# A change to a kernel

A Trainium2 kernel in raw Bass. Each change is traced through the code before it is run; then its result is given, and at the end why.

## The inputs

From the reference program:

~~~python
kernel_name = 'mk_macaron_d1_jaxref_r8_b5c540'
~~~

The reference program's inputs, by name, type and shape:

~~~text
L0_attn_hidden_states: float32 [2, 1024, 128]
L0_attn_in_proj_w: float32 [128, 512]
L0_attn_conv_w: float32 [256, 4]
L0_attn_conv_b: float32 [256]
L0_attn_x_proj_w: float32 [256, 96]
L0_attn_dt_proj_w: float32 [64, 256]
L0_attn_dt_bias: float32 [256]
L0_attn_A_log: float32 [256, 16]
L0_attn_D_param: float32 [256]
L0_attn_out_proj_w: float32 [256, 128]
L0_ffn_Wg: float32 [128, 8]
L0_ffn_bg: float32 [8]
L0_ffn_W1: float32 [8, 128, 512]
L0_ffn_b1: float32 [8, 512]
L0_ffn_W2: float32 [8, 512, 128]
L0_ffn_b2: float32 [8, 128]
L0_ffn_gamma: float32 [128]
L0_ffn_beta: float32 [128]
~~~

## The kernel

This version passes the check below. Parts that the changes do not touch are left out, as marked.

~~~python
from contextlib import ExitStack
import concourse.bass as bass
from concourse import mybir
F32 = mybir.dt.float32
F32R = mybir.dt.float32r
ALU = mybir.AluOpType
ACT = mybir.ActivationFunctionType
AX = mybir.AxisListType.X
P = 128
CT = 256
TT = CT // P
LAG = 4
EPS_LN = 1e-5
EPS_GATE = 1e-8
# ... lines 15 to 20 stand in the diff
A1, A0 = 1.267423698171514, 1.1272198435930603
B1, B0 = -0.7712079220645582, 2.0020421682902847
def wait(eng, sem, value):
    if isinstance(value, int) and value <= 0:
        return
    eng.wait_ge(sem, value)
def macaron(nc, hidden, in_w, conv_w, conv_b, xp_w, dt_w, dt_b, a_log, d_par, out_w,
            Wg, bg, W1, b1, W2, b2, gamma, beta, cw_dram, out):
    NB, L, D = hidden.shape
    E, _, DFF = W1.shape
    M = DFF // P
    DI = in_w.shape[1] // 2
    H = DI // P
    NS = a_log.shape[1]
    KC = conv_w.shape[1]
    R = dt_w.shape[0]
# ... lines 37 to 43 left out
    ROWS = NB1 + 3 * H
    with ExitStack() as ctx:
        def sb(name, shape, dt=F32):
            return ctx.enter_context(nc.sbuf_tensor(name, shape, dt))
        def sem(name):
            return ctx.enter_context(nc.semaphore(name))
# ... lines 50 to 58 left out
        xp_sb = sb("xp_sb", [P, H, R + 2 * NS])
        dtw_sb = sb("dtw_sb", [R, DI])
        wout_sb = sb("wout_sb", [P, H, D])
        b2_sb = sb("b2_sb", [E, D])
        gamma_h = sb("gamma_h", [P, D])
        beta_h = sb("beta_h", [P, D])
        bg_sb = sb("bg_sb", [P, E])
        cols = sb("cols", [P, ROWS])
        convw_sb = sb("convw_sb", [P, H, KC])
# ... lines 68 to 74 stand in the diff
        convb_col = cols[:, NB1:NB1 + H]
        dtb_col = cols[:, NB1 + H:NB1 + 2 * H]
        dpar_col = cols[:, NB1 + 2 * H:ROWS]
        xs = sb("xs", [P, NT, D])
        hid = sb("hid", [P, E * M, 2 * CT])
        rows = hid[0:ROWS, E + 2, 0:P]
        cwB = sb("cwB", [P, E, 2 * CT])
        cwT = sb("cwT", [E, 2 * CT])
# ... lines 83 to 98 left out
        sh = sb("sh", [P, 2 * TT, E])
        ex = sb("ex", [P, 2 * TT, E])
        num = lg2
        cw = sb("cw", [P, 2 * TT, E])
        eq = sb("eq", [P, 2 * TT, E])
# ... lines 104 to 118 left out
        xpad = sb("xpad", [P, H, KC - 1 + CT])
        halo = sb("halo", [P, 2, H, KC - 1])
        u = sb("u", [P, H, CT])
        zs_next = sb("zs_next", [P, H, CT])
        z_tanh, x_tanh = gated[:, 0], gated[:, 1]
        zs = sb("zs", [P, H, CT])
        dt_low = flat(xm[:, :, :])[0:R]
        bc = sb("bc", [4 * NS, CT], F32R)
        dt = sb("dt", [P, H, CT])
        dtu = sb("dtu", [P, H, CT])
        decay = sb("decay", [P, NSLOT, H, CT])
        drive = sb("drive", [P, 2, H, CT])
        state = sb("state", [P, 2, H, CT])
        seen = sb("seen", [P, 2, H, CT])
        y_acc = sb("y_acc", [P, H, CT])
        carry = sb("carry", [P, 2, H, NS])
        carry_new = sb("carry_new", [P, H, NS])
# ... lines 136 to 140 left out
        f_bank = ctx.enter_context(nc.psum_tensor("f_bank", [P, 512], F32))
        m_bank = ctx.enter_context(nc.psum_tensor("m_bank", [P, 512], F32))
# ... lines 143 to 151 left out
        split_made = sem("split_made")
        cols_turned = sem("cols_turned")
        cols_made = sem("cols_made")
        a_exp = sem("a_exp")
        scaled = sem("scaled")
        ln_f = sem("ln_f")
        rstd_f = sem("rstd_f")
        x_turned = sem("x_turned")
# ... lines 160 to 170 stand in the diff
        acc_added = sem("acc_added")
        out_turned = sem("out_turned")
        ln_o = sem("ln_o")
        rstd_o = sem("rstd_o")
        affine = sem("affine")
        ffn1_added = sem("ffn1_added")
        ffn2_added = sem("ffn2_added")
        stored = sem("stored")
# ... lines 179 to 184 left out
        xpad_made = sem("xpad_made")
        halo_set = sem("halo_set")
        z_read = sem("z_read")
        conv = sem("conv")
        x_tanhed = sem("x_tanhed")
        silu = sem("silu")
        xdbl_made = sem("xdbl_made")
        xdbl_read = sem("xdbl_read")
        dt_made = sem("dt_made")
        dt_read = sem("dt_read")
        sp_act = sem("sp_act")
        sp_dve = sem("sp_dve")
        begun = sem("begun")
        bc_spread = sem("bc_spread")
        decay_made = sem("decay_made")
        drive_made = sem("drive_made")
        scanned = sem("scanned")
        seen_made = sem("seen_made")
        y_added = sem("y_added")
        carry_kept = sem("carry_kept")
        carry_moved = sem("carry_moved")
        y_gated = sem("y_gated")
        mamba_made = sem("mamba_made")
        mamba_added = sem("mamba_added")
# ... lines 209 to 217 stand in the diff
            if not isinstance(k, int):
                return True, True
            return 0 <= k < CHUNKS, LAG <= k < UNITS
        def span(k):
            f1, f2 = parts(k)
            return (0 if f1 else TT), (2 * TT if f2 else TT)
        def chunk_ok(c):
            return not isinstance(c, int) or 0 <= c < CHUNKS
        def unit_ok(k):
            return not isinstance(k, int) or 0 <= k < UNITS
# ... lines 228 to 240 left out
        def bc_wide(n, half):
            return bc_bank[n % BB][:, half * CT:(half + 1) * CT].rearrange(
                "p (a t) -> p a t", a=1).to_broadcast([P, H, CT])
        block = ctx.enter_context(nc.Block())
        @block.sync
        def _(sp):
            for b in range(NB):
                for r in range(TT):
                    dst = xs[:, :, :].rearrange("p (q b r) d -> p q b r d", b=NB, r=TT)[:, :, b, r]
                    src = hidden[b].rearrange("(q r p) d -> p q r d", p=P, r=TT)[:, :, r]
                    sp.dma_start(dst, src).then_inc(ld_x, 16)
            sp.dma_start(rows[0:NB1, :], b1.rearrange("e (m p) -> (e m) p", p=P)).then_inc(ld_vec, 16)
            for i, v in enumerate((conv_b, dt_b, d_par)):
                sp.dma_start(rows[NB1 + H * i:NB1 + H * i + H, :],
                             v.rearrange("(h p) -> h p", p=P)).then_inc(ld_vec, 16)
            sp.dma_start(bg_sb[:, :], bg.rearrange("(a e) -> a e", a=1).to_broadcast([P, E])).then_inc(ld_vec, 16)
            sp.dma_start(hid[:, E, 0:E], Wg).then_inc(ld_vec, 16)
            for e in range(E):
                sp.dma_start(hid[:, e, :], W1[e]).then_inc(ld_w1[e], 16)
            sp.dma_start(hid[:, E + 1, 0:2 * DI], in_w).then_inc(ld_mamba, 16)
            sp.dma_start(xp_sb[:, :, :], xp_w.rearrange("(h p) n -> p h n", p=P)).then_inc(ld_mamba, 16)
            sp.dma_start(dtw_sb[:, :], dt_w).then_inc(ld_mamba, 16)
            sp.dma_start(wout_sb[:, :, :], out_w.rearrange("(h p) n -> p h n", p=P)).then_inc(ld_mamba, 16)
            def gates(k):
                t0, t1 = span(k)
                c0, c1 = t0 * P, t1 * P
                wait(sp, cwT_made, k + 1)
# ... lines 268 to 275 stand in the diff
                    c = NB * q + b
                    dst, src = rows_out[:, TT * q:TT * q + TT, :], xs[:, TT * c:TT * c + TT, :]
                else:
                    to = sp.snap(TT * q)
                    at = sp.snap(TT * NB * q + TT * b)
                    dst, src = rows_out[:, bass.ds(to, TT), :], xs[:, bass.ds(at, TT), :]
                sp.wait_ge(ffn2_added, NB * q + b + 1)
                sp.dma_start(dst, src).then_inc(stored, 16)
            for k in range(LAG + 1):
                gates(k)
            with sp.Fori(0, (CHUNKS - LAG - 1) // NB) as q:
# ... lines 287 to 290 left out
                if c + LAG + 1 < UNITS:
                    gates(c + LAG + 1)
                store(c // NB, c % NB)
            sp.wait_ge(stored, 16 * CHUNKS)
        @block.gpsimd
        def _(pool):
            g = nc.gpsimd
            g.memset(ident[:, :], 0.0).then_inc(pool_setup, 1)
# ... lines 299 to 305 stand in the diff
            g.memset(halo[:, :, :, :], 0.0)
            g.memset(carry[:, :, :, :], 0.0).then_inc(pool_setup, 1)
            pool.wait_ge(pool_setup, 2)
            def rstd_unit(k, ve, rs, needed, done):
# ... lines 310 to 319 stand in the diff
                    wait(pool, carry_moved, 2 * c)
                    pool.wait_ge(begun, 2 * c + 1)
                else:
                    pool.wait_ge(y_added, NS * c + n)
                g.tensor_tensor(flat(y_acc[:, :, :]), flat(y_acc[:, :, :]), flat(seen[:, n % 2]),
                                ALU.add).then_inc(y_added, 1)
                g.tensor_copy(carry_new[:, :, n:n + 1], state[:, n % 2, :, CT - 1:CT]).then_inc(carry_kept, 1)
            def add_expert(k, e):
                t0, t1 = span(k)
                c0, c1 = t0 * P, t1 * P
                pool.wait_ge(gate_done, E * k + e + 1)
                if e == 1:
                    wait(pool, out_turned, k)
                    g.tensor_tensor(acc[:, c0:c1], gated[:, 0, c0:c1], gated[:, 1, c0:c1], ALU.add).then_inc(acc_added, 1)
                else:
                    pool.wait_ge(acc_added, ADDS * k + e - 1)
                    g.tensor_tensor(acc[:, c0:c1], acc[:, c0:c1], gated[:, e % 2, c0:c1], ALU.add).then_inc(acc_added, 1)
            def out_affine(k):
                t0, t1 = span(k)
                pool.wait_ge(ln_o, 4 * k + 4)
                if k_is0(k):
                    pool.wait_ge(scaled, 2)
                gb = gamma_h[:, :].rearrange("p (a d) -> p a d", a=1).to_broadcast([P, t1 - t0, D])
                bb = beta_h[:, :].rearrange("p (a d) -> p a d", a=1).to_broadcast([P, t1 - t0, D])
                g.tensor_tensor(on[:, t0:t1], on[:, t0:t1], gb, ALU.mult).then_inc(affine, 1)
                pool.wait_ge(affine, 2 * k + 1)
                g.tensor_tensor(on[:, t0:t1], on[:, t0:t1], bb, ALU.add).then_inc(affine, 1)
            def k_is0(k):
                return isinstance(k, int) and k == 0
# ... lines 349 to 361 stand in the diff
                        pool.wait_ge(ln_m, 4 * c1 + 3)
                        g.tensor_tensor(m_rs[:, :], m_ve[:, :], mhalf[:, 0:TT], ALU.pow).then_inc(rstd_m, 1)
                    if e >= 1 and unit_ok(k):
                        add_expert(k, e)
                    if chunk_ok(c2):
                        for n in N_OF[e]:
                            if n >= 1:
                                add_state(c2, n - 1)
# ... lines 370 to 376 stand in the diff
            v = nc.vector
            for e in range(E):
                last = v.memset(rank[:, :, e:e + 1], float(E - e))
            last.then_inc(consts_made, 1)
            n_split = [0]
            def split(hi, lo, src):
                v.tensor_copy(hi, src).then_inc(split_made, 1)
                n_split[0] += 1
                dve.wait_ge(split_made, n_split[0])
                v.tensor_tensor(lo, src, hi.bitcast(F32), ALU.subtract).then_inc(split_made, 1)
# ... lines 387 to 389 left out
            def ln_stats(src, tiles, st, done, count):
                carry_wait()
                for j in tiles:
                    last = v.bn_stats(st[:, j, :], src(j))
# ... lines 394 to 396 left out
            def ln_moments(tiles, st, mv, ve, done, count):
# ... lines 398 to 401 left out
                t0, t1 = tiles[0], tiles[-1] + 1
                v.tensor_scalar(ve[:, t0:t1], mv[:, t0:t1, 1:2].rearrange("p a b -> p (a b)"), EPS_LN, None,
                                ALU.add).then_inc(done, 1)
            def ln_apply(src, dst, tiles, mv, rs, done):
                for j in tiles:
                    last = v.tensor_scalar(dst[:, j, :], src(j), mv[:, j, 0:1], rs[:, j:j + 1],
                                           ALU.subtract, ALU.mult)
                last.then_inc(done, 1)
            def pre_norm(k):
                tiles = range(*span(k))
                if isinstance(k, int) and k == 0:
                    dve.wait_ge(ld_x, 16 * NB * TT)
                if parts(k)[1]:
                    wait(dve, mamba_added, k - LAG + 1)
                ln_stats(lambda j: x_tile(k, j), tiles, f_st, ln_f, 4 * k)
                ln_moments(tiles, f_st, f_mv, f_ve, ln_f, 4 * k)
            def pre_apply(k):
                tiles = range(*span(k))
                dve.wait_ge(rstd_f, k + 1)
                wait(dve, x_turned, k)
                ln_apply(lambda j: x_tile(k, j), xn, tiles, f_mv, f_rs, ln_f)
            def pre_split(k):
                t0, t1 = span(k)
                c0, c1 = t0 * P, t1 * P
                dve.wait_ge(x_turned, k + 1)
                wait(dve, work_full, WORK * (k - 1) + E * M)
                if isinstance(k, int) and k == 0:
                    v.tensor_copy(x_hi[:, c0:c1], f_bank[:, c0:c1]).then_inc(x_split, 1)
                dve.wait_ge(x_split, 2 * k + 1)
                v.tensor_tensor(x_lo[:, c0:c1], f_bank[:, c0:c1], x_hi[:, c0:c1].bitcast(F32),
                                ALU.subtract).then_inc(x_split, 1)
            def router(k, i):
                t0, t1 = span(k)
                nt = t1 - t0
                cut = slice(t0, t1)
                def wide(t):
                    return t[:, cut].rearrange("p (a b) -> p a b", b=1).to_broadcast([P, nt, E])
                if i == 0:
                    dve.wait_ge(logits_made, k + 1)
                    bgw = bg_sb[:, :].rearrange("p (a e) -> p a e", a=1).to_broadcast([P, nt, E])
                    made = v.tensor_tensor(lg[:, cut], f_bank[:, t0 * E:t1 * E].rearrange("p (a e) -> p a e", e=E),
                                           bgw, ALU.add)
                    made.then_inc(route, 1)
                    return
                dve.wait_ge(route, ROUTE * k + i)
# ... lines 447 to 453 stand in the diff
                elif i == 4:
                    made = v.tensor_tensor(eq[:, cut], eq[:, cut], rank[:, cut], ALU.mult)
                elif i == 5:
                    made = v.tensor_reduce(best[:, cut], eq[:, cut], AX, ALU.max)
                elif i == 6:
                    made = v.tensor_tensor(first[:, cut], eq[:, cut], wide(best), ALU.is_equal)
                elif i == 7:
                    made = v.scalar_tensor_tensor(lg2[:, cut], first[:, cut], FAR, lg[:, cut], ALU.mult, ALU.add)
                elif i == 8:
                    made = v.tensor_reduce(top[:, cut], lg2[:, cut], AX, ALU.max)
                elif i == 9:
                    made = v.tensor_tensor(eq[:, cut], lg2[:, cut], wide(top), ALU.is_equal)
                elif i == 10:
                    made = v.tensor_tensor(eq[:, cut], eq[:, cut], rank[:, cut], ALU.mult)
                elif i == 11:
                    made = v.tensor_reduce(best[:, cut], eq[:, cut], AX, ALU.max)
                elif i == 12:
                    made = v.tensor_tensor(both[:, cut], eq[:, cut], wide(best), ALU.is_equal)
# ... lines 472 to 486 stand in the diff
                    made = v.tensor_tensor(cw[:, cut], num[:, cut], wide(den), ALU.mult)
                made.then_inc(route, 1)
            def cw_copy(k):
                t0, t1 = span(k)
                c0, c1 = t0 * P, t1 * P
                dve.wait_ge(cw_turned, k + 1)
                wait(dve, cw_stored, 16 * k)
                wait(dve, out_turned, k)
                v.tensor_copy(cwT[:, c0:c1], f_bank[0:E, c0:c1]).then_inc(cwT_made, 1)
            def gate(k, e):
# ... lines 497 to 504 stand in the diff
            def out_norm(k):
                tiles = range(*span(k))
                dve.wait_ge(out_turned, k + 1)
                ln_stats(lambda j: f_bank[:, j * D:(j + 1) * D], tiles, o_st, ln_o, 4 * k)
                ln_moments(tiles, o_st, o_mv, o_ve, ln_o, 4 * k)
            def out_apply(k):
                tiles = range(*span(k))
                dve.wait_ge(rstd_o, k + 1)
                ln_apply(lambda j: f_bank[:, j * D:(j + 1) * D], on, tiles, o_mv, o_rs, ln_o)
            def out_add(k):
                f1, f2 = parts(k)
                dve.wait_ge(affine, 2 * k + 2)
                if f1:
                    v.tensor_tensor(x_chunk(k), x_chunk(k), on[:, 0:TT], ALU.add).then_inc(ffn1_added, 1)
                if f2:
                    v.tensor_tensor(x_chunk(k - LAG), x_chunk(k - LAG), on[:, TT:2 * TT], ALU.add).then_inc(ffn2_added, 1)
# ... lines 521 to 526 left out
            def m_apply(c):
                dve.wait_ge(rstd_m, c + 1)
                wait(dve, dt_made, c)
                ln_apply(m_tile(c), xm, range(TT), m_mv, m_rs, ln_m)
            def m_split(c):
                dve.wait_ge(xm_turned, c + 1)
                wait(dve, inz_made, c)
                dve.wait_ge(xm_split, 2 * c + 1)
                v.tensor_tensor(xm_lo[:, :], m_bank[:, 0:CT], xm_hi[:, :].bitcast(F32), ALU.subtract).then_inc(xm_split, 1)
            def m_halo(c):
                dve.wait_ge(xpad_made, c + 1)
                v.tensor_copy(xpad[:, :, 0:KC - 1], halo[:, 0]).then_inc(halo_set, 1)
                dve.wait_ge(halo_set, 3 * c + 1)
                v.tensor_copy(halo[:, 0], halo[:, 1]).then_inc(halo_set, 1)
                dve.wait_ge(halo_set, 3 * c + 2)
                v.tensor_copy(halo[:, 1], xpad[:, :, CT:CT + KC - 1]).then_inc(halo_set, 1)
            def m_carry(c):
                dve.wait_ge(carry_kept, NS * c + NS)
                v.tensor_copy(carry[:, 0], carry[:, 1]).then_inc(carry_moved, 1)
# ... lines 546 to 565 stand in the diff
                if of_z:
                    dve.wait_ge(z_read, 2 * c + 2)
                else:
                    dve.wait_ge(x_tanhed, c + 1)
# ... lines 570 to 580 stand in the diff
            def m_softplus(c):
                base = [SPD * c]
                def step(ins):
                    ins.then_inc(sp_dve, 1)
                    base[0] = base[0] + 1
                    dve.wait_ge(sp_dve, base[0])
                dve.wait_ge(sp_act, SPA * c + 2)
                step(v.scalar_tensor_tensor(flat(sp_s4), flat(sp_tanh), 1.0, flat(sp_exp), ALU.add, ALU.mult))
                dve.wait_ge(sp_act, SPA * c + 4)
                step(v.tensor_scalar(flat(sp_b), flat(sp_b), LEAD / 4, B0 * LEAD / 4, ALU.mult, ALU.add))
                dve.wait_ge(sp_act, SPA * c + 5)
                step(v.scalar_tensor_tensor(flat(sp_b), flat(sp_a), A0, flat(sp_b), ALU.add, ALU.mult))
                step(v.tensor_tensor(flat(sp_b), flat(sp_b), flat(sp_s4), ALU.mult))
                dve.wait_ge(dt_read, 2 * c + 2)
                wait(dve, decay_made, NS * c)
                step(v.tensor_tensor(flat(dt[:, :, :]), flat(sp_b), flat(sp_pos), ALU.add))
                v.tensor_tensor(flat(dtu[:, :, :]), flat(dt[:, :, :]), flat(u[:, :, :]), ALU.mult).then_inc(sp_dve, 1)
            def m_state(c, n, routes=()):
                if n < NS:
                    dve.wait_ge(bc_spread, NS * c + n + 1)
                    if n == 0:
                        dve.wait_ge(sp_dve, SPD * c + SPD)
                    if n >= 2:
                        dve.wait_ge(scanned, NS * c + n - 1)
                    v.tensor_tensor(drive[:, n % 2], dtu[:, :, :], bc_wide(n, 0), ALU.mult).then_inc(drive_made, 1)
                for step in routes[0:1]:
                    router(*step)
                if n >= 1:
                    dve.wait_ge(scanned, NS * c + n)
                    wait(dve, y_added, NS * c + n - 2)
                    v.tensor_tensor(seen[:, (n - 1) % 2], state[:, (n - 1) % 2], bc_wide(n - 1, 1),
                                    ALU.mult).then_inc(seen_made, 1)
                for step in routes[1:2]:
                    router(*step)
                if n < NS:
                    dve.wait_ge(drive_made, NS * c + n + 1)
                    dve.wait_ge(decay_made, NS * c + n + 1)
                    wait(dve, carry_kept, NS * c + n - 1)
                    if n >= 2:
                        dve.wait_ge(seen_made, NS * c + n - 1)
                    if n == 0:
                        wait(dve, carry_moved, 2 * c)
                    for h in range(H):
                        last = v.tensor_tensor_scan(state[:, n % 2, h], decay[:, n % NSLOT, h], drive[:, n % 2, h],
                                                    carry[:, 0, h, n:n + 1], ALU.mult, ALU.add)
                        if h == 0:
                            for step in routes[2:3]:
                                router(*step)
                    last.then_inc(scanned, 1)
                for step in routes[3:]:
                    router(*step)
            def m_gate(c):
                dve.wait_ge(y_added, NS * c + NS)
                dve.wait_ge(begun, 2 * c + 2)
                v.tensor_tensor(flat(y_acc[:, :, :]), flat(y_acc[:, :, :]), flat(zs[:, :, :]), ALU.mult).then_inc(y_gated, 1)
            def m_add(c):
                dve.wait_ge(mamba_made, c + 1)
                v.tensor_tensor(x_chunk(c), x_chunk(c), m_bank[:, 0:TT * D].rearrange("p (a d) -> p a d", d=D),
                                ALU.add).then_inc(mamba_added, 1)
            dve.wait_ge(ld_vec, 16 * 6)
            split(wg_hi[:, :], wg_lo[:, :], hid[:, E, 0:E])
            pre_norm(0)
            dve.wait_ge(consts_made, 1)
            dve.wait_ge(pool_setup, 2)
            pre_apply(0)
            for e in range(2):
# ... lines 647 to 653 stand in the diff
                split(w1_hi[:, e], w1_lo[:, e], hid[:, e, :])
            dve.wait_ge(ld_mamba, 16 * 8)
            split(win_hi[:, :], win_lo[:, :], hid[:, E + 1, 0:2 * DI])
            dve.wait_ge(cols_turned, 1)
            v.tensor_copy(cols[:, :], m_bank[:, 0:ROWS]).then_inc(cols_made, 1)
            dve.wait_ge(cols_made, 1)
            v.tensor_scalar(convb_col, convb_col, 0.5, None, ALU.mult)
            v.tensor_scalar(flat(convw_sb[:, :, :]), flat(convw_sb[:, :, :]), 0.5, None, ALU.mult)
            v.tensor_scalar(gamma_h[:, :], gamma_h[:, :], 0.5, None, ALU.mult).then_inc(scaled, 1)
            v.tensor_scalar(beta_h[:, :], beta_h[:, :], 0.5, None, ALU.mult).then_inc(scaled, 1)
            dve.wait_ge(ident_made, 1)
            v.tensor_copy(pick[0:2 * NS, :], ident[0:2 * NS, 0:2 * NS])
# ... lines 666 to 679 stand in the diff
                            m_silu(c2, False)
                        if e == 6:
                            m_xdbl(c2)
                    if chunk_ok(c3):
                        m_state(c3, N_A + e, state_routes)
                    else:
                        for step in state_routes:
                            router(*step)
                    if e == 0 and chunk_ok(c2):
                        m_halo(c2)
                        m_conv(c2, other_routes)
                    else:
                        if e == 2 and chunk_ok(c2):
                            m_silu(c2, True)
                        for step in other_routes:
# ... lines 695 to 701 stand in the diff
                for e in range(E):
                    if unit_ok(k):
                        gate(k, e)
                    if e == 0 and chunk_ok(c3):
                        m_gate(c3)
                    if e == 0 and chunk_ok(c1):
                        m_norm(c1)
                    if e == 0 and chunk_ok(c2):
                        m_softplus(c2)
# ... lines 711 to 717 left out
                    if unit_ok(k + 1):
# ... lines 719 to 724 left out
                    if chunk_ok(c2):
                        for n in N_OF[e]:
                            m_state(c2, n)
            over_units(dve, body)
        @block.scalar
        def _(act):
            s = nc.scalar
            act.dma_start(gamma_h[:, :], gamma.rearrange("(a e) -> a e", a=1).to_broadcast([P, D])).then_inc(ld_mamba, 16)
            act.dma_start(beta_h[:, :], beta.rearrange("(a e) -> a e", a=1).to_broadcast([P, D])).then_inc(ld_mamba, 16)
            act.dma_start(a_neg[:, :, :], a_log.rearrange("(h p) n -> p h n", p=P)).then_inc(ld_mamba, 16)
            act.dma_start(convw_sb[:, :, :], conv_w.rearrange("(h p) n -> p h n", p=P)).then_inc(ld_mamba, 16)
# ... lines 736 to 739 left out
            s.activation(flat(a_neg[:, :, :]), flat(a_neg[:, :, :]), ACT.Exp).then_inc(a_exp, 1)
            act.wait_ge(cols_made, 1)
            def gelu(k, e, m):
                t0, t1 = span(k)
                c0, c1 = t0 * P, t1 * P
                i = e * M + m
                act.wait_ge(work_full, WORK * k + i + 1)
                if isinstance(k, int) and k == 0 and i == 0:
# ... lines 748 to 759 stand in the diff
                s.activation(flat(zs_next[:, :, :]), m_bank[:, :], ACT.Copy, scale=0.5).then_inc(z_read, 1)
                wait(act, acc_added, ADDS * (c + 2))
                s.activation(z_tanh, m_bank[:, :], ACT.Tanh, scale=0.5).then_inc(z_read, 1)
# ... lines 763 to 768 stand in the diff
                    act.wait_ge(pool_setup, 2)
                wait(act, scanned, NS * c)
                wait(act, seen_made, NS * c)
                wait(act, carry_kept, NS * c)
                for h in range(H):
                    src = m_bank[:, h * CT:(h + 1) * CT]
                    last = s.activation(sp_abs[:, h], src, ACT.Abs, bias=dtb_col[:, h:h + 1])
                last.then_inc(dt_read, 1)
                for h in range(H):
                    src = m_bank[:, h * CT:(h + 1) * CT]
                    last = s.activation(sp_pos[:, h], src, ACT.Relu, bias=dtb_col[:, h:h + 1])
                last.then_inc(dt_read, 1)
            def m_softplus(c):
                act.wait_ge(dt_read, 2 * c + 1)
                s.activation(flat(sp_exp), flat(sp_abs), ACT.Exp, scale=-1.0).then_inc(sp_act, 1)
                s.activation(flat(sp_tanh), flat(sp_abs), ACT.Tanh, scale=0.5, bias=sp_bias[:, 0:1]).then_inc(sp_act, 1)
                act.wait_ge(sp_dve, SPD * c + 1)
                s.activation(flat(sp_sq), flat(sp_s4), ACT.Square, scale=0.25).then_inc(sp_act, 1)
                act.wait_ge(sp_act, SPA * c + 3)
                s.activation(flat(sp_b), flat(sp_sq), ACT.Square, bias=sp_bias[:, 2:3]).then_inc(sp_act, 1)
                s.activation(flat(sp_a), flat(sp_sq), ACT.Square, bias=sp_bias[:, 1:2]).then_inc(sp_act, 1)
            def m_begin(c):
                wait(act, mamba_made, c)
                for h in range(H):
                    last = s.activation(y_acc[:, h], u[:, h], ACT.Copy, scale=dpar_col[:, h:h + 1])
                last.then_inc(begun, 1)
                s.activation(flat(zs[:, :, :]), flat(zs_next[:, :, :]), ACT.Copy).then_inc(begun, 1)
            def x_high(k):
                t0, t1 = span(k)
                c0, c1 = t0 * P, t1 * P
                act.wait_ge(x_turned, k + 1)
                wait(act, work_full, WORK * (k - 1) + E * M)
                s.activation(x_hi[:, c0:c1], f_bank[:, c0:c1], ACT.Copy).then_inc(x_split, 1)
            def m_high(c):
                act.wait_ge(xm_turned, c + 1)
                wait(act, inz_made, c)
                s.activation(xm_hi[:, :], m_bank[:, 0:CT], ACT.Copy).then_inc(xm_split, 1)
            def decays(c, n):
                if n == 0:
                    act.wait_ge(sp_dve, SPD * c + SPD - 1)
                wait(act, scanned, NS * c + n - NSLOT + 1)
                for h in range(H):
                    last = s.activation(decay[:, n % NSLOT, h], dt[:, h], ACT.Exp, scale=a_neg[:, h, n:n + 1])
                last.then_inc(decay_made, 1)
            def body(k):
                c1, c2 = k - 1, k - 2
                for e in range(E):
# ... lines 816 to 824 stand in the diff
                            m_pre(c2)
                if chunk_ok(c2):
                    m_softplus(c2)
                    for n in range(2):
                        decays(c2, n)
                    m_begin(c2)
                    for n in range(2, N_HIGH):
                        decays(c2, n)
                if chunk_ok(c1):
                    m_high(c1)
                if chunk_ok(c2):
                    for n in range(N_HIGH, N_X):
                        decays(c2, n)
                if unit_ok(k + 1):
                    x_high(k + 1)
                if chunk_ok(c2):
                    for n in range(N_X, NS):
                        decays(c2, n)
# ... lines 843 to 846 left out
        def _(pe):
# ... lines 848 to 854 left out
            def turn_x(k):
                pe.wait_ge(ln_f, 4 * k + 4)
                wait(pe, cwT_made, k)
                for j in range(*span(k)):
                    last = t.transpose(f_bank[:, j * P:(j + 1) * P], xn[:, j, :], ident[:, :])
                last.then_inc(x_turned, 1)
            def logits(k):
                pe.wait_ge(x_split, 2 * k + 2)
                for j in range(*span(k)):
# ... lines 864 to 869 left out
            def turn_cw(k):
                pe.wait_ge(route, ROUTE * k + ROUTE)
                wait(pe, ln_o, 4 * k)
                for j in range(*span(k)):
                    last = t.transpose(f_bank[0:E, j * P:(j + 1) * P], cw[:, j, :], ident[:, :])
                last.then_inc(cw_turned, 1)
            def w1(k, e, m):
                t0, t1 = span(k)
                c0, c1 = t0 * P, t1 * P
# ... lines 879 to 881 left out
                if i < WB:
                    wait(pe, gate_done, E * (k - 1) + last_use(E, i) + 1)
                else:
                    pe.wait_ge(gelu_done, E * M * k + i - WB + 1)
                cut = slice(m * P, (m + 1) * P)
                three(work[i % WB][:, c0:c1], w1_hi[:, e, cut], w1_lo[:, e, cut],
                      x_hi[:, c0:c1], x_lo[:, c0:c1]).then_inc(work_full, 1)
            def w2_(k, e):
                t0, t1 = span(k)
                c0, c1 = t0 * P, t1 * P
# ... lines 892 to 897 left out
                for m in range(M):
                    last = t.matmul(work[e % WB][:, c0:c1], w2[:, e, m, :], hid[:, e * M + m, c0:c1],
                                    start=m == 0, stop=m == M - 1)
                last.then_inc(work_full, 1)
            def turn_out(k):
                pe.wait_ge(acc_added, ADDS * k + ADDS)
                if unit_ok(k + 1):
                    pe.wait_ge(route, ROUTE * (k + 1) + 1)
                for j in range(*span(k)):
# ... lines 907 to 909 left out
                last.then_inc(out_turned, 1)
            def turn_xm(c):
                pe.wait_ge(ln_m, 4 * c + 4)
                wait(pe, mamba_added, c - 1)
                for j in range(TT):
                    last = t.transpose(m_bank[:, j * P:(j + 1) * P], xm[:, j, :], ident[:, :])
                last.then_inc(xm_turned, 1)
# ... lines 917 to 923 stand in the diff
                                 xm_hi[:, :], xm_lo[:, :])
                last.then_inc(done, 1)
            def x_proj(c):
                pe.wait_ge(silu, 2 * c + 2)
                pe.wait_ge(z_read, 2 * c + 2)
                for h in range(H):
                    last = t.matmul(m_bank[0:R + 2 * NS, 0:CT], xp_sb[:, h, :], u[:, h, :], start=h == 0, stop=h == H - 1)
                last.then_inc(xdbl_made, 1)
            def dt_proj(c):
                pe.wait_ge(xdbl_read, 3 * c + 3)
                for h in range(H):
                    last = t.matmul(m_bank[:, h * CT:(h + 1) * CT], dtw_sb[:, h * P:(h + 1) * P], dt_low,
                                    start=True, stop=True)
                last.then_inc(dt_made, 1)
            def spread(c, n):
                pe.wait_ge(xdbl_read, 3 * c + 3)
                wait(pe, seen_made, NS * c + max(n - BB + 1, 0))
                bank = bc_bank[n % BB]
                for i, row in enumerate((n, NS + n)):
                    one = pick[:, row:row + 1].to_broadcast([4 * NS, P])
                    last = t.matmul(bank[:, i * CT:(i + 1) * CT], one, bc[:, :], start=True, stop=True)
                last.then_inc(bc_spread, 1)
            def out_proj(c):
# ... lines 947 to 949 left out
                for j in range(TT):
                    for h in range(H):
                        last = t.matmul(m_bank[:, j * D:(j + 1) * D], y_acc[:, h, j * P:(j + 1) * P], wout_sb[:, h, :],
                                        start=h == 0, stop=h == H - 1)
# ... lines 954 to 956 left out
            t.transpose(m_bank[:, 0:ROWS], rows, ident[0:ROWS, 0:ROWS]).then_inc(cols_turned, 1)
            turn_x(0)
            logits(0)
            def body(k):
                c1, c2, c3 = k - 1, k - 2, k - 3
                for e in range(E):
                    if unit_ok(k):
                        for m in range(M):
                            w1(k, e, m)
                    if chunk_ok(c3) and N_A + e < NS:
# ... lines 967 to 973 stand in the diff
                    if e == 0:
                        in_proj(c2, 1, inz_made)
                    if e == 5:
                        x_proj(c2)
                    if e == 7:
                        dt_proj(c2)
                for e in range(E):
                    if unit_ok(k):
# ... lines 982 to 984 left out
                    if chunk_ok(c2):
                        if e == 1:
                            pe.wait_ge(cols_made, 2)
                        for n in N_OF[e]:
                            spread(c2, n)
# ... lines 990 to 994 left out
                    if e == 5 and unit_ok(k + 1):
                        turn_x(k + 1)
                    if e == 7 and unit_ok(k + 1):
# ... lines 998 to 1018 left out
~~~

## The check

Each version is built for the chip and then run in the instruction-level simulator with its race detector on. The run must end, and the outputs must be finite and agree with the reference within bounds. A version can fail by a data race, a semaphore race, a deadlock, NaN or inf, wrong values, a read of memory that it has not written, or a refusal by the build. The simulator fills memory that was never written with NaN and refuses most reads of bytes that still belong to an earlier tile. The race detector takes semaphore waits and drains, with what follows from them, as order. Queue order serves between TensorE's matmuls and transposes, except in the row-tile case below; on another engine it does not order a compute instruction's write after an earlier compute instruction's read, whatever the distance. It also counts as data races, when nothing orders them, two engines on one PSUM bank and 32-partition quadrant, reads included; two matmuls from different row tiles of one tiling mode into one bank and quadrant; and two Pool instructions in which different Q7 cores both read or both write the same 16 partitions, the cores being counted from each operand's start partition. A wait on an engine's compute instruction covers its earlier compute instructions. Most reads of SBUF or PSUM bytes last written under another tensor's name are refused, padding included.

## Change 1, to the kernel above

~~~diff
--- before.py
+++ after.py
@@ -15,6 +15,7 @@
 FAR = -3.0e38
 NSLOT = 8
 WB = 3
+SPREAD = 2
 BB = 3
 HALF_LN2 = 0.34657359027997264
 LEAD = 0.28174657258139
@@ -68,7 +69,6 @@
         a_neg = sb("a_neg", [P, H, NS])
         ident = sb("ident", [P, P])
         pick = sb("pick", [2 * 2 * NS, 2 * NS], F32R)
-        euler = sb("euler", [P, 2 * TT, E])
         mhalf = sb("mhalf", [P, 2 * TT])
         rank = sb("rank", [P, 2 * TT, E])
         b1_col = cols[:, 0:NB1]
@@ -160,11 +160,11 @@
         x_split = sem("x_split")
         logits_made = sem("logits_made")
         route = sem("route")
-        powers = sem("powers")
+        tanhs = sem("tanhs")
         cw_turned = sem("cw_turned")
         cwT_made = sem("cwT_made")
         cw_stored = sem("cw_stored")
-        cw_spread = sem("cw_spread")
+        cw_spread = [sem(f"cw_spread_{i}") for i in range(E // SPREAD)]
         work_full = sem("work_full")
         gelu_done = sem("gelu_done")
         gate_done = sem("gate_done")
@@ -209,9 +209,9 @@
         N_OF = {0: [], 1: [], 2: [0], 3: [1], 4: [2, 3], 5: [4, 5], 6: [6, 7], 7: [8]}
         N_A = 9
         N_HIGH, N_X = 10, 14
-        ROUTE = 20
-        ROUTES = {0: range(10), 1: range(10, 14), 2: range(14, ROUTE)}
-        ROUTES.update({e: () for e in range(3, E)})
+        ROUTE = 23
+        ROUTES = {0: range(10), 1: range(10, 14), 2: range(14, 19), 3: range(19, ROUTE)}
+        ROUTES.update({e: () for e in range(4, E)})
         SPD = 6
         SPA = 5
         def parts(k):
@@ -268,8 +268,10 @@
                 sp.dma_start(cw_dram[:, c0:c1], cwT[:, c0:c1]).then_inc(cw_stored, 16)
                 wait(sp, gate_done, E * k)
                 sp.wait_ge(cw_stored, 16 * k + 16)
-                src = cw_dram[:, c0:c1].rearrange("(a e) c -> a e c", a=1).to_broadcast([P, E, c1 - c0])
-                sp.dma_start(cwB[:, :, c0:c1], src).then_inc(cw_spread, 16)
+                for i in range(E // SPREAD):
+                    e0, e1 = SPREAD * i, SPREAD * i + SPREAD
+                    src = cw_dram[e0:e1, c0:c1].rearrange("(a e) c -> a e c", a=1).to_broadcast([P, SPREAD, c1 - c0])
+                    sp.dma_start(cwB[:, e0:e1, c0:c1], src).then_inc(cw_spread[i], 16)
             def store(q, b):
                 rows_out = out[b].rearrange("(q p) d -> p q d", p=P)
                 if isinstance(q, int):
@@ -299,7 +301,6 @@
             pool.wait_ge(pool_setup, 1)
             g.affine_select(out=ident[:, :], in_=ident[:, :], compare_op=ALU.not_equal, fill=1.0, base=0,
                             pattern=[[-1, P]], channel_multiplier=1).then_inc(ident_made, 1)
-            g.memset(euler[:, :, :], 2.718281828459045)
             g.memset(mhalf[:, :], -0.5)
             for i, value in enumerate((HALF_LN2, A1, B1)):
                 g.memset(sp_bias[:, i:i + 1], value)
@@ -310,10 +311,6 @@
                 t0, t1 = span(k)
                 pool.wait_ge(needed, 4 * k + 3)
                 g.tensor_tensor(rs[:, t0:t1], ve[:, t0:t1], mhalf[:, t0:t1], ALU.pow).then_inc(done, 1)
-            def softmax_powers(k):
-                t0, t1 = span(k)
-                pool.wait_ge(route, ROUTE * k + 3)
-                g.tensor_tensor(ex[:, t0:t1], euler[:, t0:t1], sh[:, t0:t1], ALU.pow).then_inc(powers, 1)
             def add_state(c, n):
                 pool.wait_ge(seen_made, NS * c + n + 1)
                 if n == 0:
@@ -349,13 +346,11 @@
             def body(k):
                 c1, c2, c3 = k - 1, k - 2, k - 3
                 for e in range(E):
-                    if e == 0 and unit_ok(k) and not k_is0(k):
-                        softmax_powers(k)
                     if chunk_ok(c3):
                         add_state(c3, N_A + e - 1)
                     if e == 1 and unit_ok(k - 1):
                         rstd_unit(k - 1, o_ve, o_rs, ln_o, rstd_o)
-                    if e == 2 and unit_ok(k - 1):
+                    if e == 3 and unit_ok(k - 1):
                         out_affine(k - 1)
                 for e in range(E):
                     if e == 0 and chunk_ok(c1):
@@ -370,7 +365,6 @@
                     if e == 3 and unit_ok(k + 1):
                         rstd_unit(k + 1, f_ve, f_rs, ln_f, rstd_f)
             rstd_unit(0, f_ve, f_rs, ln_f, rstd_f)
-            softmax_powers(0)
             over_units(pool, body)
         @block.vector
         def _(dve):
@@ -447,7 +441,7 @@
                 if i == 1:
                     made = v.tensor_reduce(top[:, cut], lg[:, cut], AX, ALU.max)
                 elif i == 2:
-                    wait(dve, powers, k)
+                    wait(dve, tanhs, k)
                     made = v.tensor_tensor(sh[:, cut], lg[:, cut], wide(top), ALU.subtract)
                 elif i == 3:
                     made = v.tensor_tensor(eq[:, cut], lg[:, cut], wide(top), ALU.is_equal)
@@ -472,15 +466,21 @@
                 elif i == 13:
                     made = v.tensor_tensor(both[:, cut], both[:, cut], first[:, cut], ALU.add)
                 elif i == 14:
-                    dve.wait_ge(powers, k + 1)
+                    dve.wait_ge(tanhs, k + 1)
+                    made = v.tensor_scalar(eq[:, cut], ex[:, cut], -1.0, 1.0, ALU.mult, ALU.add)
+                elif i == 15:
+                    made = v.reciprocal(eq[:, cut], eq[:, cut])
+                elif i == 16:
+                    made = v.scalar_tensor_tensor(ex[:, cut], ex[:, cut], 1.0, eq[:, cut], ALU.add, ALU.mult)
+                elif i == 17:
                     made = v.tensor_tensor(num[:, cut], ex[:, cut], both[:, cut], ALU.mult)
-                elif i == 15:
+                elif i == 18:
                     made = v.tensor_reduce(whole[:, cut], ex[:, cut], AX, ALU.add)
-                elif i == 16:
+                elif i == 19:
                     made = v.tensor_reduce(den[:, cut], num[:, cut], AX, ALU.add)
-                elif i == 17:
+                elif i == 20:
                     made = v.scalar_tensor_tensor(den[:, cut], whole[:, cut], EPS_GATE, den[:, cut], ALU.mult, ALU.add)
-                elif i == 18:
+                elif i == 21:
                     made = v.reciprocal(den[:, cut], den[:, cut])
                 else:
                     wait(dve, cw_turned, k)
@@ -497,8 +497,8 @@
                 t0, t1 = span(k)
                 c0, c1 = t0 * P, t1 * P
                 dve.wait_ge(work_full, WORK * k + E * M + e + 1)
-                if e == 0:
-                    dve.wait_ge(cw_spread, 16 * k + 16)
+                if e % SPREAD == 0:
+                    dve.wait_ge(cw_spread[e // SPREAD], 16 * k + 16)
                 wait(dve, acc_added, ADDS * k + (max(1, e - 2) if e >= 2 else 0))
                 v.tensor_tensor(gated[:, e % 2, c0:c1], work[e % WB][:, c0:c1], cwB[:, e, c0:c1],
                                 ALU.mult).then_inc(gate_done, 1)
@@ -546,20 +546,15 @@
                 dve.wait_ge(carry_moved, 2 * c + 1)
                 v.tensor_copy(carry[:, 1], carry_new[:, :, :]).then_inc(carry_moved, 1)
             def m_conv(c, routes=()):
-                wait(dve, begun, 2 * c)
-                for h in range(H):
-                    last = v.tensor_scalar(u[:, h], xpad[:, h, 0:CT], convw_sb[:, h, 0:1],
-                                           convb_col[:, h:h + 1], ALU.mult, ALU.add)
-                last.then_inc(conv, 1)
-                for t in range(1, KC):
-                    for step in routes[2 * t - 2:2 * t - 1]:
+                for t in range(KC - 1):
+                    for step in routes[2 * t:2 * t + 1]:
                         router(*step)
-                    dve.wait_ge(conv, KC * c + t)
+                    dve.wait_ge(conv, KC * c + t + 1)
                     for h in range(H):
                         last = v.scalar_tensor_tensor(u[:, h], xpad[:, h, t:t + CT], convw_sb[:, h, t:t + 1],
                                                       u[:, h], ALU.mult, ALU.add)
                         if h == 0:
-                            for step in routes[2 * t - 1:2 * t]:
+                            for step in routes[2 * t + 1:2 * t + 2]:
                                 router(*step)
                     last.then_inc(conv, 1)
             def m_silu(c, of_z):
@@ -570,11 +565,6 @@
                 a = flat((zs_next if of_z else u)[:, :, :])
                 v.scalar_tensor_tensor(a, z_tanh if of_z else x_tanh, 1.0, a, ALU.add, ALU.mult).then_inc(silu, 1)
             def m_xdbl(c):
-                dve.wait_ge(xdbl_made, c + 1)
-                wait(dve, dt_made, c)
-                v.tensor_copy(dt_low, m_bank[0:R, 0:CT]).then_inc(xdbl_read, 1)
-                wait(dve, bc_spread, NS * c)
-                v.tensor_copy(bc[0:2 * NS, :], m_bank[R:R + 2 * NS, 0:CT]).then_inc(xdbl_read, 1)
                 dve.wait_ge(xdbl_read, 3 * c + 2)
                 v.tensor_tensor(bc[2 * NS:4 * NS, :], m_bank[R:R + 2 * NS, 0:CT],
                                 bc[0:2 * NS, :].bitcast(F32), ALU.subtract).then_inc(xdbl_read, 1)
@@ -647,7 +637,7 @@
                 dve.wait_ge(ld_w1[e], 16)
                 split(w1_hi[:, e], w1_lo[:, e], hid[:, e, :])
             pre_split(0)
-            for i in range(ROUTE):
+            for i in range(14):
                 router(0, i)
             for e in range(2, E):
                 dve.wait_ge(ld_w1[e], 16)
@@ -666,14 +656,14 @@
             v.tensor_copy(pick[2 * NS:4 * NS, :], ident[2 * NS:4 * NS, 2 * NS:4 * NS]).then_inc(cols_made, 1)
             dve.wait_ge(a_exp, 1)
             v.tensor_scalar(flat(a_neg[:, :, :]), flat(a_neg[:, :, :]), -1.0, None, ALU.mult).then_inc(cols_made, 1)
+            for i in range(14, ROUTE):
+                router(0, i)
             def body(k):
                 c1, c2, c3 = k - 1, k - 2, k - 3
                 for e in range(E):
                     routes = [(k, i) for i in ROUTES[e]] if unit_ok(k) and not (isinstance(k, int) and k == 0) else []
                     state_routes, other_routes = routes[:4], routes[4:]
-                    if e == 2 and unit_ok(k - 1):
-                        out_apply(k - 1)
-                    if e == 4 and unit_ok(k):
+                    if e == 5 and unit_ok(k):
                         cw_copy(k)
                     if chunk_ok(c2):
                         if e == 4:
@@ -695,7 +685,9 @@
                             router(*step)
                     if e == 1 and unit_ok(k - 1):
                         out_norm(k - 1)
-                    if e == 3 and unit_ok(k - 1):
+                    if e == 2 and unit_ok(k - 1):
+                        out_apply(k - 1)
+                    if e == 4 and unit_ok(k - 1):
                         out_add(k - 1)
                 if chunk_ok(c3):
                     m_carry(c3)
@@ -748,12 +740,21 @@
                     act.wait_ge(split_made, 2 * (E + 2))
                 s.activation(hid[:, i, c0:c1], work[i % WB][:, c0:c1], ACT.Gelu,
                              bias=b1_col[:, i:i + 1]).then_inc(gelu_done, 1)
+            def softmax_tanh(k):
+                t0, t1 = span(k)
+                act.wait_ge(route, ROUTE * k + 3)
+                s.activation(ex[:, t0:t1], sh[:, t0:t1], ACT.Tanh, scale=0.5).then_inc(tanhs, 1)
             def m_xin(c):
                 act.wait_ge(inx_made, c + 1)
                 wait(act, conv, KC * c)
                 wait(act, halo_set, 3 * c)
                 s.activation(xpad[:, :, KC - 1:], m_bank[:, :].rearrange("p (h t) -> p h t", h=H),
                              ACT.Copy).then_inc(xpad_made, 1)
+                wait(act, sp_dve, SPD * c)
+                for h in range(H):
+                    last = s.activation(u[:, h], m_bank[:, h * CT:(h + 1) * CT], ACT.Identity,
+                                        scale=convw_sb[:, h, KC - 1:KC], bias=convb_col[:, h:h + 1])
+                last.then_inc(conv, 1)
             def m_zin(c):
                 act.wait_ge(inz_made, c + 1)
                 wait(act, begun, 2 * c)
@@ -763,6 +764,11 @@
             def m_xtanh(c):
                 act.wait_ge(conv, KC * c + KC)
                 s.activation(x_tanh, flat(u[:, :, :]), ACT.Tanh).then_inc(x_tanhed, 1)
+            def m_xdbl(c):
+                act.wait_ge(xdbl_made, c + 1)
+                s.activation(dt_low, m_bank[0:R, 0:CT], ACT.Copy).then_inc(xdbl_read, 1)
+                wait(act, bc_spread, NS * c)
+                s.activation(bc[0:2 * NS, :], m_bank[R:R + 2 * NS, 0:CT], ACT.Copy).then_inc(xdbl_read, 1)
             def m_pre(c):
                 act.wait_ge(dt_made, c + 1)
                 if isinstance(c, int) and c == 0:
@@ -816,9 +822,13 @@
                     if unit_ok(k):
                         for m in range(M):
                             gelu(k, e, m)
+                    if e == 0 and unit_ok(k):
+                        softmax_tanh(k)
                     if chunk_ok(c2):
                         if e == 1:
                             m_zin(c2)
+                        if e == 6:
+                            m_xdbl(c2)
                         if e == 3:
                             m_xtanh(c2)
                         if e == 7:
@@ -917,7 +927,7 @@
             def in_proj(c, z, done):
                 pe.wait_ge(xm_split, 2 * c + 2)
                 if z:
-                    pe.wait_ge(xpad_made, c + 1)
+                    pe.wait_ge(conv, KC * c + 1)
                 for h in range(H):
                     at = z * DI + h * P
                     last = three(m_bank[:, h * CT:(h + 1) * CT], win_hi[:, at:at + P], win_lo[:, at:at + P],
@@ -967,7 +977,7 @@
                         spread(c3, N_A + e)
                     if e == 1 and unit_ok(k - 1):
                         turn_out(k - 1)
-                    if e == 3 and unit_ok(k):
+                    if e == 4 and unit_ok(k):
                         turn_cw(k)
                     if not chunk_ok(c2):
                         continue
~~~

### Trace

1. The hunks in order.
 - Constant `SPREAD = 2`; buffer `euler` dropped.
 - Semaphore `powers` becomes `tanhs`; `cw_spread` becomes a list of `E // SPREAD`.
 - `ROUTE` 20→23, with `ROUTES` over e = 0..3.
 - `gates`: one spread DMA becomes several slices of `cwB`.
 - Pool: euler memset and `softmax_powers` gone; `out_affine` moves e 2→3.
 - `router`: steps 14–16 are new, later steps renumbered. `gate` waits per slice.
 - `m_conv`: the last tap and the bias leave DVE. `m_xdbl`: two copies leave DVE.
 - DVE prologue: steps 14..22 of unit 0 come after the setup. `cw_copy` moves to e=5, `out_apply` to the end of e=2, `out_add` to e=4.
 - ACT: `softmax_tanh`, a write of `u` in `m_xin`, `m_xdbl`.
 - PE: `in_proj` z waits on `conv`; `turn_cw` moves to e=4.

2. Route arithmetic. With t = tanh(s/2), steps 14–16 give `eq = 1 - t`, then its reciprocal, then `(t + 1) * eq`, which is e^s. `sh = lg - top` is at most 0, so t lies in (-1, 0] and 1 - t in [1, 2]: no division by zero. The cancellation in 1 + t costs about 1e-7 absolute, beside a leading weight of 1. `eq` was last read at step 12 and `num = lg2` at step 9; each step waits `route >= ROUTE*k + i`, so the same-engine reads of earlier results are ordered.

3. Are `ex` and `sh` safe between ACT and DVE? ACT waits `ROUTE * k + 3`, met after step 2 writes `sh`. For unit k+1 that wait covers DVE's reads of `ex` at steps 17 and 18 of unit k. Step 2 waits `tanhs` k before overwriting `sh`; step 14 waits k+1. Both hazards are closed.

4. Can unit 0 hang? DVE runs steps 0..13, all splits (2·(E+2) increments), cols, pick and a_neg, and then waits `tanhs >= 1`. ACT reaches `softmax_tanh(0)` after the gelus of e=0, which need `split_made 2 * (E + 2)` and `cols_made 1`; DVE supplies both before that wait. PE's `w1(0, 0, m)` needs the e=0 split and `gelu_done`. No cycle.

5. A middle trip, body k. At e=0 DVE emits steps 0–9: four in `m_state(c3, 9)` and six in `m_conv`. If KC is 4, slots 2t and 2t+1 for t=0..2 cover those six, as the old indices did. ACT's tanh follows its e=0 gelus. At e=2 DVE does 14..18; at e=3, 19..22. `turn_cw` on PE at e=4 needs `route` 23(k+1) and `ln_o` 4k, the latter from `out_apply(k-1)` at the end of e=2. `cw_copy(k)` heads e=5. At e=4 DVE needs `spread(c3, 13)`, which PE issues before `turn_cw`, and `affine`, which Pool issues at e=3 after `add_state(c3, 11)`. Scan 13 needs `carry_kept` 16·c3+12 if NS is 16, and that is the very copy Pool has done by then. The chain runs forward.

6. `f_bank`: `turn_out(k-1)` writes, `out_norm` and `out_apply` read, `turn_cw(k)` waits `ln_o, 4 * k`, `cw_copy` reads, and `turn_x(k+1)` waits `cwT_made, k` at its own k. Moving the reads later leaves each PE write behind a wait. `on` is guarded by `affine, 2 * k + 2`.

7. Spread DMAs. Each slice has its own semaphore, one increment of 16 per unit. The Trainium skill's page on DMA says that only the full 16 means all data has landed and that transfers in flight sharing a semaphore can mislead; here slices never share one. `gate` waits at e = 0, 2, 4, 6 and odd e follow on DVE. Refilling `cwB` waits `gate_done, E * k`. The next write of `cw_dram` follows `cwT_made` of the next unit, which DVE issues after all gates of this one, hence after every slice. Closed.

8. The convolution. Tap KC-1 reads `xpad[KC-1 : KC-1+CT]`, exactly what `m_xin` writes from `m_bank`, so `Identity` with per-partition scale and bias gives the same term. The ScalarE page allows `[128,1]` pointer scale and bias. Are `convw_sb` and `convb_col` already halved? `inx_made` needs `xm_split` 2c+2, an increment of DVE's `m_split`, which comes after setup in DVE's stream; closed. Count: ACT gives 1, DVE KC-1, total KC; `m_xin(c)` first waits `conv, KC * c`, so increments cannot mix.

9. Does tap 0 see its halo? `m_halo` writes `xpad[:, :, 0:KC-1]` and DVE waits `halo_set, 3 * c + 1` before going on. Yes.

10. `u` is overwritten by ACT while ACT's own `m_begin(c-1)` read it; queue order does not serve, and DVE's old `wait(dve, begun, 2 * c)` is gone. What orders them? `sp_dve SPD*c` covers `dtu` and DVE's earlier uses of `u`, not `m_begin(c-1)`. Between the two, ACT runs `decays(c-1, n)`, each waiting `scanned >= NS*c' + n - 7`, c' = c-1. At n=13 that is scan 5 done; scan 5 waited `carry_kept NS*c' + 4`; Pool's copies follow `pool.wait_ge(begun, 2 * c + 1)` in `add_state(c', 0)`. So `begun` reaches ACT through Pool and DVE. The printed decays up to `N_X` stand before `x_high`; the call of `m_xin` is in left-out lines, but the last printed decay block precedes those. Ordered. PE's `x_proj(c-1)` read is covered by `inx_made`.

11. `m_bank` in `m_xin`: PE's z projection now waits `conv, KC * c + 1`, the last ACT read. DVE does not read the bank in between.

12. `m_xdbl` on ACT. `dt_low` aliases `xm`: `dt_proj(c-1)` precedes `x_proj(c)` on PE, so `xdbl_made` covers it, and `m_apply(c+1)` waits `dt_made, c` at its own c. `bc[0:2*NS]` waits `bc_spread, NS * c`; DVE's upper half follows through `xdbl_read` 3c+2, which also separates the two engines on the bank. ACT's next increment needs `x_proj(c+1)`, after `dt_proj(c)` waited 3c+3. At e=6 ACT's `bc_spread` needs `spread(c3, 15)`, issued by PE at e=6 and needing only `seen` 12 from DVE's e=4. No cycle. An `F32R` output from an ACT copy is also what `x_high` writes.

13. Removed waits: DVE's `xdbl_made`, `dt_made` and `bc_spread` are carried by `xdbl_read`; euler's memset carried no increment. Space shrinks by one tile.

14. Weighing: no fault found. The riskiest new access is ACT's write of `u` in `m_xin`, closed by `wait(act, scanned, NS * c + n - NSLOT + 1)` together with Pool's `begun` wait. The forecast is a pass, with some doubt left for lines not printed.

Verdict before the run: it passes the check (chance of passing: 88 in 100).

### Result

The version passed the check.

## Why change 1 passed

A near version deadlocked:

~~~text
DeadlockException: Deadlock detected!
simulate(): machine quiescent with 24 timeline(s) still parked — deadlock:
  core 0 I-1166: parked on SemWait { wait: SyncWait { sync_type: semaphore, id: 126, ant_name: Some("tanhs"), wait_mode: sem_ge_imm, wait_value: Some(1), wait_reg: None }, receive_overhead_ns: 7 }
  core 0 I-210: parked on SemWait { wait: SyncWait { sync_type: semaphore, id: 136, ant_name: Some("gate_done"), wait_mode: sem_ge_imm, wait_value: Some(2), wait_reg: None }, receive_overhead_ns: 35 }
[cut]
~~~

From that version to this one:

~~~diff
--- before.py
+++ after.py
@@ -638,5 +638,5 @@
                 split(w1_hi[:, e], w1_lo[:, e], hid[:, e, :])
             pre_split(0)
-            for i in range(ROUTE):
+            for i in range(14):
                 router(0, i)
             for e in range(2, E):
@@ -657,4 +657,6 @@
             dve.wait_ge(a_exp, 1)
             v.tensor_scalar(flat(a_neg[:, :, :]), flat(a_neg[:, :, :]), -1.0, None, ALU.mult).then_inc(cols_made, 1)
+            for i in range(14, ROUTE):
+                router(0, i)
             def body(k):
                 c1, c2, c3 = k - 1, k - 2, k - 3
~~~

Unit 0 is the weak place. Router step 14 now makes DVE block on ACT at `dve.wait_ge(tanhs, k + 1)`. ACT reaches `softmax_tanh(0)` only after `act.wait_ge(cols_made, 1)` and the gelus of e = 0, the first of which holds `act.wait_ge(split_made, 2 * (E + 2))`. That total is wg, E slices of w1 and win, two increments each, all from DVE.

This version runs `for i in range(14):` first, then the remaining splits, the cols copy, the pick copies and a_neg, and only then `for i in range(14, ROUTE):`. Every increment ACT needs stands ahead of DVE's wait.

The near version ran `for i in range(ROUTE):` after only wg and w1 of e = 0 and 1 were split. DVE stops at step 14, the later splits and `cols_made` never come, and ACT cannot issue the tanh. The message shows `tanhs` parked with wait_value 1, likely I-1166 being that step for k = 0. The park on `gate_done` at 2 is likely Pool's `add_expert(0, 1)`, whose wait is E·0 + 1 + 1; it is a consequence.

The deciding rule comes from the code: each engine's stream stops at its wait, so an increment placed behind that wait cannot help satisfy it. The message shows the park on `tanhs`; ACT's own park is not among its printed lines, so that half of the cycle is read from the code.

The trace in hindsight. Step 4 decided it: it names the tanh wait, the `split_made` total and `cols_made 1`, and finds DVE's increments ahead of the wait, which is exactly where the near version broke. Recounts agree: slots 2t and 2t+1 cover six routes for KC of 4, decay 13 waits six scans, and `spread(c3, 15)` waits 13 seen increments, the last being index 12. Step 10 leans on the left-out call of `m_xin`, step 11 on the left-out call of `m_add`, and step 5 assumes KC and NS. The pass settles these orders in the simulator, along with the `u` overwrite and the `F32R` copy of step 12; nothing here was run on a chip.

To carry over. When a step moves to another engine and its result is awaited in a prologue, list every wait in front of the new producer, and check that the awaiting engine issues those increments before it blocks.
